# A change to a kernel

A Trainium2 kernel in raw Bass. Each change is traced through the code before it is run; then its result is given, and at the end why.

## The inputs

From the reference program:

~~~python
kernel_name = 'mk_seq_postln_d2_jaxref_r4_35d30b'
~~~

The reference program's inputs, by name, type and shape:

~~~text
L0_attn_hidden_states: float32 [2, 1024, 512]
L0_attn_W_in: float32 [512, 2096]
L0_attn_conv_w: float32 [1056, 4]
L0_attn_conv_b: float32 [1056]
L0_attn_A_log: float32 [16]
L0_attn_D_skip: float32 [16]
L0_attn_dt_bias: float32 [16]
L0_attn_norm_w: float32 [1024]
L0_attn_W_out: float32 [1024, 512]
L0_ffn_weight: float32 [512, 512]
L0_ffn_scale: float32 [512]
L1_attn_w_y: float32 [512, 512]
L1_attn_b_y: float32 [512]
L1_attn_w_x: float32 [512, 512]
L1_attn_b_x: float32 [512]
L1_attn_conv_w: float32 [4, 512]
L1_attn_conv_b: float32 [512]
L1_attn_a_param: float32 [512]
L1_attn_w_ig: float32 [512, 512]
L1_attn_b_ig: float32 [512]
L1_attn_w_ag: float32 [512, 512]
L1_attn_b_ag: float32 [512]
L1_attn_w_out: float32 [512, 512]
L1_attn_b_out: float32 [512]
L1_ffn_gate_w: int32 [2048, 512]
L1_ffn_gate_scale: float32 [2048]
L1_ffn_up_w: int32 [2048, 512]
L1_ffn_up_scale: float32 [2048]
L1_ffn_down_w: int32 [512, 2048]
L1_ffn_down_scale: float32 [512]
~~~

## The kernel

This version passes the check below. Parts that the changes do not touch are left out, as marked.

~~~python
from contextlib import ExitStack
import concourse.bass as bass
from concourse import mybir
P = 128
D = 512
KD = D // P
F32 = mybir.dt.float32
F32R = mybir.dt.float32r
I32 = mybir.dt.int32
ACT = mybir.ActivationFunctionType
ALU = mybir.AluOpType
EPS = 1e-5
# ... lines 13 to 34 left out
        self.sem, self.value = sem, value
    def wait(self, eng, count):
        eng.wait_ge(self.sem, self.value + count)
class Order:
    def __init__(self, eng, sem):
        self.eng, self.sem, self.count = eng, sem, 0
    def __call__(self, ins):
        self.after(self.mark(ins))
    def mark(self, ins):
        self.count += 1
        ins.then_inc(self.sem, 1)
# ... lines 46 to 48 left out
def wait(eng, sem, value):
    if not isinstance(value, int) or value > 0:
        eng.wait_ge(sem, value)
def inverse_root(pool, order, v, powers, out):
    order(pool.tensor_tensor(v, v, powers[:, 0:1].broadcast_to(v.shape), ALU.add))
    return pool.tensor_tensor(out, v, powers[:, 1:2].broadcast_to(v.shape), ALU.pow)
def mamba2(nc, signals, psum, ident, powers, x_in, x_turned, x_out, da_d, c_d, w_x, w_bc, w_gate, w_out, conv, head_terms, d_skip, norm_w, fill, space, following):
    T = 256
    B = 2
    C = T // P
    NT = x_in.shape[0] // (B * C)
    NS = NT * B
    DI = w_x.shape[1]
    M = DI // P
    H = head_terms.shape[0]
    HD = DI // H
    N = 16
    G = 2
    HG = H // G
    R = 2
    Q = 4
    HQ = H // Q
# ... lines 71 to 73 left out
    def sem(name):
        return signals("a_" + name)
    sb = Sbuf(nc, *space)
# ... lines 77 to 87 left out
    L = [sb(f"a_L{j}", [P, H, P], F32) for j in range(C)]
    xdt = sb("a_xdt", [P, C, DI], F32)
    S = sb("a_S", [P, B, G, HQ * HD], F32)
    tmp = sb("a_tmp", [P, G, HQ * HD], F32)
    ex = sb("a_ex", [P, G, T], F32)
    scan_end = sb.at
    wo = (sb("a_woh", [P, M, D], F32R), sb("a_wol", [P, M, D], F32R))
# ... lines 95 to 98 left out
    stage = [sb_y(f"a_stage{i}", [P, 2 * D], F32) for i in range(4)]
    sg = sb("a_sg", [P, M, T], F32)
    xs.append(sb("a_xs1", [P, M, T], F32))
    xr = sb("a_xr", [P, C, D], F32)
# ... lines 103 to 110 left out
    hold = sb("a_hold", [P, 1], F32)
    stats = sb("a_stats", [P, C, 6], F32)
    mv = sb("a_mv", [P, C, 4], F32)
# ... lines 114 to 125 left out
    by_head = slice(Z0, Z0 + H)
# ... lines 127 to 135 left out
    ps_o = (ps_m, psum[:, 6])
# ... lines 137 to 139 left out
    s_x, s_xr, s_st = ([sem(f"{n}{j}") for j in range(C)] for n in ("x", "xr", "st"))
# ... lines 141 to 145 left out
        sem(n) for n in ("xp", "pre", "acc", "xc", "xs", "halo", "xtr", "xdt", "dx"))
# ... lines 147 to 152 left out
        sem(n) for n in ("ya", "yg", "yh", "sq", "yl", "tree", "ssqp", "rv", "rs"))
    s_op, s_res, s_var, s_std, s_done = (sem(n) for n in ("op", "res", "var", "std", "done"))
    s_dve, s_pool, s_act = sem("dve_order"), sem("pool_order"), sem("act_order")
    pieces = [(w_bc.rearrange("(k p) n -> p k n", p=P), wb[0], wb[1], KD, None)]
    for w_dram, w in ((w_x, wx), (w_gate, wg)):
        for p in range(4):
            own = slice(2 * p * P, (2 * p + 2) * P)
            pieces.append((w_dram.rearrange("(k p) n -> p k n", p=P)[:, :, own], w[0][:, :, own], w[1][:, :, own], KD, None))
# ... lines 161 to 165 left out
    def staged(i):
        w, n = pieces[i][1], pieces[i][3]
        if n is None:
            return following[i - NW][0]
        return stage[i % 4][:, 0:n * w.shape[2]].rearrange("p (a n) -> p a n", a=n)
    def chunk(dram, s, j):
        return dram[s % B * NT * C + s // B * C + j]
    def heads(q):
        return slice(q * HQ, (q + 1) * HQ)
    def cols(j):
        return slice(j * P, (j + 1) * P)
    def rows(r):
        return slice(r * 64, (r + 1) * 64)
    def ks(j):
        return slice(j * KD // C, (j + 1) * KD // C)
    def sync(sp, following_stage):
        def load_x(s):
            for j in range(C):
                wait(sp, s_xl, C * (s - 1) + j + 1)
                sp.dma_start(xf[:, ks(j), :], x_turned[s % B * NT + s // B, :, ks(j), :]).then_inc(s_x[j], 16)
# ... lines 186 to 195 left out
        def residual(s):
            for j in range(C):
                wait(sp, s_st[j], 16 * s)
                sp.dma_start(xr[:, j, :], chunk(x_in, s, j)).then_inc(s_xr[j], 16)
        def store(s):
            for j in range(C):
                sp.wait_ge(s_done, C * s + j + 1)
                sp.dma_start(chunk(x_out, s, j), xr[:, j, :]).then_inc(s_st[j], 16)
# ... lines 204 to 248 left out
        for j in range(C):
            sp.wait_ge(s_st[j], 16 * NS)
    def gpsimd(pool, following_stage):
        order = Order(pool, s_pool)
# ... lines 253 to 267 left out
        for r in range(R):
            own = mask[rows(r)]
            pool.affine_select(out=own, in_=own, compare_op=ALU.is_ge, fill=0.0, base=0,
                               pattern=[[-N, HQ]], channel_multiplier=1).then_inc(s_const, 1)
            pool.wait_ge(s_const, 12 + HQ + 2 * r)
            pool.affine_select(out=own, in_=own, compare_op=ALU.is_ge, fill=0.0, base=N - 1,
                               pattern=[[N, HQ]], channel_multiplier=-1).then_inc(s_const, 1)
        pool.wait_ge(s_const, 15 + HQ)
        def tree(n):
            j = n % C
            sq = sg[:, :, cols(j)]
            pool.wait_ge(s_sq, n + 1)
            order(pool.tensor_tensor(sq[:, 0:4], sq[:, 0:4], sq[:, 4:8], ALU.add))
            order(pool.tensor_tensor(sq[:, 0:2], sq[:, 0:2], sq[:, 2:4], ALU.add))
            pool.tensor_tensor(sq[:, 0], sq[:, 0], sq[:, 1], ALU.add).then_inc(s_tree, 1)
# ... lines 283 to 286 left out
        def norm(n):
            j = n % C
            pool.wait_ge(s_var, n + 1)
            order(inverse_root(pool, order, mv[:, j, 1:2], powers, mv[:, j, 2:3]))
            order(pool.tensor_tensor(mv[:, j, 3:4], mv[:, j, 0:1], powers[:, 3:4], ALU.mult))
            pool.tensor_tensor(mv[:, j, 3:4], mv[:, j, 3:4], mv[:, j, 2:3], ALU.mult).then_inc(s_std, 1)
# ... lines 293 to 322 left out
    def scalar(act, following_stage):
        order = Order(act, s_act)
        def high_piece(i):
            _, hi, _, _, m = pieces[i]
            act.wait_ge(s_stage[i % 4], 16 * (i // 4 + 1))
            if m is None:
# ... lines 329 to 361 left out
        def high_y(n):
# ... lines 363 to 367 left out
            act.activation(ygh[j], xs[s % 2][:, :, cols(j)], ACT.Copy).then_inc(s_yh, 1)
        def square(n):
            s, j = n // C, n % C
            act.activation(sg[:, :, cols(j)], xs[s % 2][:, :, cols(j)], ACT.Square, scale=DI ** -0.5).then_inc(s_sq, 1)
# ... lines 372 to 379 left out
        def silu(s, q):
            act.wait_ge(s_xc, M * s + 2 * q + 2)
            own = xs[s % 2][:, 2 * q:2 * q + 2, :]
            act.activation(own, own, ACT.Silu).then_inc(s_xs, 1)
        def tokens(s, q):
# ... lines 385 to 388 left out
            for j in range(C):
                for i in range(HQ):
                    h = q * HQ + i
                    ins = act.activation(xdt[:, j, h * HD:(h + 1) * HD], ps_t[:, q % 2, 2 * j + i // 2, i % 2 * HD:(i % 2 + 1) * HD],
                                         ACT.Copy, scale=dt[:, j, h:h + 1])
            ins.then_inc(s_xdt, 1)
        def skip(s, q):
            act.wait_ge(s_xtr, 4 * s + q + 1)
            for m in (2 * q, 2 * q + 1):
                ins = act.activation(xs[s % 2][:, m, :], xs[s % 2][:, m, :], ACT.Copy, scale=dsk[:, m:m + 1])
            ins.then_inc(s_dx, 1)
# ... lines 400 to 403 left out
        def own_heads(n):
            act.wait_ge(s_stp, n + 1)
            wait(act, s_su, G * n)
            for i in range(HQ):
                ins = act.activation(tmp.rearrange("p g (h d) -> p g h d", h=HQ)[:, :, i, :],
                                     ps_m.rearrange("p (g h d) -> p g h d", g=G, h=HQ)[:, :, i, :], ACT.Copy, scale=mask[:, i:i + 1])
            ins.then_inc(s_stm, 1)
        def normalize(n):
            j = n % C
            act.wait_ge(s_std, n + 1)
            act.activation(xr[:, j, :], xr[:, j, :], ACT.Identity, bias=mv[:, j, 3:4], scale=mv[:, j, 2:3]).then_inc(s_done, 1)
# ... lines 415 to 494 left out
    def vector(dve, following_stage):
        order = Order(dve, s_dve)
        scanned = {}
        def low_piece(i):
            _, hi, lo, _, m = pieces[i]
            dve.wait_ge(s_whi, i + 1)
            if m is None:
                dve.tensor_tensor(lo, staged(i), hi.bitcast(F32), ALU.subtract).then_inc(s_wlo, 1)
            else:
                for k in range(2):
                    ins = dve.scalar_tensor_tensor(out=lo[:, k, :], in0=staged(i)[:, k, :], scalar=nrm[:, m + k:m + k + 1],
                                                   in1=hi[:, k, :].bitcast(F32), op0=ALU.mult, op1=ALU.subtract)
                ins.then_inc(s_wlo, 1)
        def taps(dst, src, vec, done):
            for k in range(3):
                ins = dve.scalar_tensor_tensor(out=dst, in0=src[:, k:k + T], scalar=vec[:, k:k + 1], in1=dst, op0=ALU.mult, op1=ALU.add)
                if k < 2:
                    order(ins)
            ins.then_inc(done, 1)
        def turn(s):
            for j in range(C):
                dve.wait_ge(s_xh, C * s + j + 1)
                dve.tensor_tensor(xtl[:, ks(j), :], xf[:, ks(j), :], xth[:, ks(j), :].bitcast(F32), ALU.subtract).then_inc(s_xl, 1)
# ... lines 518 to 525 left out
        def mean_sq(n):
            j = n % C
            dve.wait_ge(s_sp, n + 1)
            dve.tensor_scalar(rs[:, j, 0:1], ps_q[:, j:j + 1], EPS, None, ALU.add).then_inc(s_rv, 1)
        def residual(n):
# ... lines 531 to 535 left out
            dve.scalar_tensor_tensor(out=out, in0=ps_o[j], scalar=rs[:, j, 1:2], in1=out, op0=ALU.mult, op1=ALU.add).then_inc(s_res, 1)
            dve.wait_ge(s_res, n + 1)
            order(dve.bn_stats(stats[:, j, :], out))
            dve.memset(hold, 0.0)
            dve.bn_aggr(mv[:, j, 0:2], stats[:, j, :]).then_inc(s_var, 1)
        def normalize(n):
            j = n % C
            out = xr[:, j, :]
            dve.wait_ge(s_std, n + 1)
            dve.tensor_scalar(out, out, mv[:, j, 0:1], mv[:, j, 2:3], ALU.subtract, ALU.mult).then_inc(s_done, 1)
        def conv_pair(s, p):
# ... lines 547 to 550 left out
            for k in range(3):
                for m in pair:
# ... lines 553 to 557 left out
                    ins = dve.scalar_tensor_tensor(out=out, in0=xpre[:, m, k:k + T], scalar=cvec[:, m, k:k + 1], in1=out,
                                                   op0=ALU.mult, op1=ALU.add)
                    if k < 2:
                        tapped[m] = order.mark(ins)
                    else:
                        ins.then_inc(s_xc, 1)
        def cumulate(s):
            dve.wait_ge(s_exd, 16 * G * HG * (s + 1))
            for g in range(G):
                for j in range(C):
                    last = order.mark(dve.tensor_tensor_scan(ex[:, g, cols(j)], ex[:, g, cols(j)], zero.broadcast_to([P, P]), 1.0, ALU.mult, ALU.add))
# ... lines 569 to 572 left out
            dve.tensor_tensor(ex, ex, exc.unsqueeze(1).broadcast_to([P, G, T]), ALU.mult).then_inc(s_ex, 1)
        def scan(n, half):
            s, j = n // C, n % C
            if half == 0:
                dve.wait_ge(s_L[j], 16 * s + 16)
                order(dve.memset(L[j][:, :, 0:1], 0.0))
            for q in (2 * half, 2 * half + 1):
                own = L[j][:, heads(q), :].rearrange("p h t -> p (h t)")
                scanned[j] = order.mark(dve.tensor_tensor_scan(own, own, ident4.rearrange("p h t -> p (h t)"), 0.0, ALU.mult, ALU.add))
        def weigh(n):
# ... lines 583 to 586 left out
            dve.tensor_tensor(bw[:, j], btok[:, j, :].unsqueeze(1).broadcast_to([P, H, N]),
                              L[j][:, :, P - 1:P].broadcast_to([P, H, N]), ALU.mult).then_inc(s_bw, 1)
        def mix(n, r):
# ... lines 590 to 592 left out
            own = L[j].rearrange("p (g r h) t -> p g r (h t)", g=G, r=R)[:, :, r, :].rearrange("p g (h t) -> p g h t", h=HQ)
            dve.tensor_tensor(own, own, gs[:, j, :].unsqueeze(1).unsqueeze(1).broadcast_to([P, G, HQ, P]), ALU.mult).then_inc(s_mx, 1)
        def update(n):
# ... lines 596 to 599 left out
            for g in range(G):
                dve.scalar_tensor_tensor(out=S[:, b, g, :], in0=S[:, b, g, :], scalar=et[:, g, j:j + 1], in1=tmp[:, g, :],
                                         op0=ALU.mult, op1=ALU.add).then_inc(s_su, 1)
        def output(n, r):
# ... lines 604 to 606 left out
            own = xs[s % 2].rearrange("p (g r m) t -> p g r m t", g=G, r=R)[:, :, r, :, cols(j)]
            dve.tensor_tensor(own, ps_y[:, r].rearrange("p (g m) t -> p g m t", g=G), own, ALU.add).then_inc(s_ya, 1)
        def gating(n):
            s, j = n // C, n % C
            own = xs[s % 2][:, :, cols(j)]
            dve.wait_ge(s_ya, R * (n + 1))
            dve.wait_ge(s_sg, 4 * (s + 1))
            dve.tensor_tensor(own, own, sg[:, :, cols(j)], ALU.mult).then_inc(s_yg, 1)
        def low(n):
# ... lines 616 to 618 left out
            dve.tensor_tensor(ygl[j], xs[s % 2][:, :, cols(j)], ygh[j].bitcast(F32), ALU.subtract).then_inc(s_yl, 1)
# ... lines 620 to 626 left out
        dve.tensor_scalar(nega, nega, -1.0, None, ALU.mult).then_inc(s_prep, 1)
# ... lines 628 to 705 left out
    def tensor(pe, following_stage):
# ... lines 707 to 712 left out
        def bc(s):
            pe.wait_ge(s_xl, C * s + C)
            wait(pe, s_stm, C * (s - 1) + 1)
            wait(pe, s_res, C * (s - 2) + 1)
            three(ps_m[:, 0:T], lambda i, k: wb[i][:, k, :], lambda c, k: x[c][:, k, :], 0, KD, KD).then_inc(s_bp, 1)
        def turn_steps(s):
            pe.wait_ge(s_dt, s + 1)
            wait(pe, s_gs, s)
            for j in range(C):
                last = pe.transpose(ps_f[:, 256 + j * H:256 + (j + 1) * H], steps[:, cols(j)], ident[by_head, by_head])
            last.then_inc(s_zt, 1)
        def gram(s):
            pe.wait_ge(s_cs, s + 1)
            pe.wait_ge(s_rdt, s + 1)
            for j in range(C):
                pe.transpose(ps_f[:, j * N:(j + 1) * N], bcs[0:N, cols(j)], ident[0:N, 0:N])
            for j in range(C):
                last = pe.matmul(ps_f[:, 256 + j * P:256 + (j + 1) * P], bcs[0:N, cols(j)], cs[:, cols(j)], start=True, stop=True)
            last.then_inc(s_gp, 1)
        def out_proj(n, half):
            s, j = n // C, n % C
            y = (ygh[j], ygl[j])
            if half == 0:
# ... lines 736 to 742 left out
            last = three(ps_o[j], lambda i, k: y[i][:, k, :], lambda c, k: wo[c][:, k, :], 4 * half, 4 * half + 4, M)
            if half:
                last.then_inc(s_op, 1)
        def sum_sq(n):
# ... lines 747 to 750 left out
            pe.matmul(ps_q[:, j:j + 1], sg[:, 0, cols(j)], ones, start=True, stop=True).then_inc(s_sp, 1)
        def x_proj(s, p):
# ... lines 753 to 758 left out
            for half in range(2):
                m = 2 * p + half
                last = three(ps_r[:, p % 2, half, :], lambda i, k: wx[i][:, k, m * P:(m + 1) * P], lambda c, k: x[c][:, k, :], 0, KD, KD)
            last.then_inc(s_xp, 1)
        def x_turn(s, q):
            pe.wait_ge(s_xs, 4 * s + q + 1)
            wait(pe, s_xdt, 4 * s + q - 2 + 1)
            for j in range(C):
                for i in range(2):
                    last = pe.transpose(ps_t[:, q % 2, 2 * j + i, :], xs[s % 2][:, 2 * q + i, cols(j)], ident)
# ... lines 769 to 779 left out
        def state(n):
# ... lines 781 to 783 left out
            if j == 0:
                wait(pe, s_res, C * (s - 1) + 1)
# ... lines 786 to 797 left out
        def scan_out(n):
# ... lines 799 to 804 left out
            wait(pe, s_res, C * s)
            for i in range(2):
                for g in range(G):
                    for r in range(R):
                        last = pe.matmul(ps_y[:, r, 2 * g + i, :], S[rows(r), b, g, i * P:(i + 1) * P], ex[rows(r), g, cols(j)],
# ... lines 810 to 872 left out
    last = {"transposes": (s_xdt, 4 * NS), "projections": (s_sg, 4 * NS), "residual": (s_res, C * NS), "mean_sq": (s_rv, C * NS),
            "gate": (s_gate, 4 * NS), "output": (s_op, C * NS), "low_output": (s_yl, C * (NS - 1)),
            "again": {"small": Again(s_small, 64), "late": Again(s_L[0], 16 * NS), "down": Again(s_L[1], 16 * NS),
                      "x": [Again(s_stage[i], 16 * len(range(i, len(pieces), 4))) for i in range(4)],
                      "st": [Again(s_st[j], 16 * NS) for j in range(C)], "r": [Again(s_xr[j], 16 * NS) for j in range(C)]}}
    split = [(s_wlo, NW + 1 + i) for i in range(len(following))]
    return (sync, gpsimd, scalar, vector, tensor), last, split, (scan_at, scan_end, sb.end, at_xf, at_xs)
def bounded_rg_lru(nc, signals, psum, ident, powers, x_in, x_out, scale, vectors, b_out, W, split, last, spaces, room, ahead):
    T = 256
    B = 2
    C = T // P
    NT = x_in.shape[0] // (B * C)
    NS = B * NT
    M = KD
# ... lines 887 to 889 left out
    def sem(name):
        return signals("c_" + name)
    sb, sb_early, sb_tokens, sb_main = (Sbuf(nc, *space) for space in spaces)
    xb = [None, None]
    room["slot0"] = sb_early.at
    xb[0] = sb_early("c_xb0", [P, C, D], F32)
    room["ob"] = sb_early.at
    ob = sb_early("c_ob", [P, C, D], F32)
# ... lines 898 to 905 left out
    xb[1] = sb("c_xb1", [P, C, D], F32)
    room["scl"] = sb.at
    scl = sb("c_scl", [P, D], F32)
# ... lines 909 to 911 left out
    hold = sb("c_hold", [P, 1], F32)
    stats = sb("c_stats", [P, C, 6], F32)
    mv = sb("c_mv", [P, C, 4], F32)
# ... lines 915 to 931 left out
    xb.append(sb_main("c_xb2", [P, C, D], F32))
    bo = sb_main("c_bo", [P, D], F32)
# ... lines 934 to 936 left out
    ps_o = psum[:, 2:4]
# ... lines 938 to 941 left out
    s_st = [sem(f"st{j}") for j in range(C)]
# ... lines 943 to 946 left out
        sem(n) for n in ("xb", "pre", "edge", "acc", "conv", "cvh", "cvl"))
    s_yp, s_y, s_ig, s_ag, s_gx, s_ga, s_a, s_a2, s_gc, s_one, s_mu, s_hchain = (
        sem(n) for n in ("yp", "y", "ig", "ag", "gx", "ga", "a", "a2", "gc", "one", "mu", "hchain"))
    s_hy, s_hyh, s_hyl, s_bo, s_out, s_res, s_var, s_std, s_ln = (
        sem(n) for n in ("hy", "hyh", "hyl", "bo", "out", "res", "var", "std", "ln"))
    s_dve, s_pool = sem("dve_order"), sem("pool_order")
    def chunk(dram, s, j):
        return dram[s % B * NT * C + s // B * C + j]
    def cols(j):
        return slice(j * P, (j + 1) * P)
# ... lines 957 to 960 left out
    def sync(sp):
        def load_x(s):
            for j in range(C):
                wait(sp, s_ln, C * (s - SLOTS) + j + 1)
                sp.dma_start(slot(s)[:, j, :], chunk(x_in, s, j)).then_inc(s_x[s % SLOTS][j], 16)
        def store(s):
            for j in range(C):
                sp.wait_ge(s_ln, C * s + j + 1)
                sp.dma_start(chunk(x_out, s, j), finished(s)[:, j, :]).then_inc(s_st[j], 16)
# ... lines 970 to 972 left out
        def main(following_stage):
# ... lines 974 to 991 left out
            for j in range(C):
                sp.wait_ge(s_st[j], 16 * NS)
        return {"load_x": load_x, "constants": constants, "main": main}
    def gpsimd(pool):
        order = Order(pool, s_pool)
# ... lines 997 to 999 left out
        def bound(s):
# ... lines 1001 to 1004 left out
            order(pool.tensor_scalar(f, nm, TINY, None, ALU.add))
            order(pool.tensor_tensor(f, f, powers[:, 3:4].broadcast_to([P, C]), ALU.pow))
            pool.wait_ge(s_th, s + 1)
            order(pool.tensor_tensor(f, f, th, ALU.mult))
            order(pool.tensor_tensor(g, f, nrm, ALU.mult))
            order(pool.tensor_scalar(g, g, TINY, None, ALU.max))
            order(pool.tensor_tensor(g, g, powers[:, 3:4].broadcast_to([P, C]), ALU.pow))
            order(pool.tensor_scalar(g, g, LIMIT, 1.0, ALU.mult, ALU.min))
            pool.tensor_tensor(f, f, g, ALU.mult).then_inc(s_f, 1)
# ... lines 1014 to 1017 left out
        def norm(s):
            for j in range(C):
                pool.wait_ge(s_var, C * s + j + 1)
                inverse_root(pool, order, mv[:, j, 1:2], powers, mv[:, j, 2:3]).then_inc(s_std, 1)
        def out_bias(s):
            for j in range(C):
                pool.wait_ge(s_xt, C * s + j + 1)
                pool.tensor_tensor(slot(s)[:, j, :], slot(s)[:, j, :], bo, ALU.add).then_inc(s_bo, 1)
# ... lines 1026 to 1034 left out
        def main(following_stage):
# ... lines 1036 to 1038 left out
            for s in range(NS):
# ... lines 1040 to 1046 left out
                pool.tensor_tensor(gx, gx, cv, ALU.mult).then_inc(s_gc, 1)
# ... lines 1048 to 1056 left out
    def scalar(act):
        def turn_in(s):
            if s == 0:
                act.wait_ge(*last["low_output"])
            for j in range(C):
                act.wait_ge(s_bt, C * s + j + 1)
                act.activation(bxh[:, :, cols(j)], ps_t[:, j], ACT.Copy).then_inc(s_bh, 1)
        def square(s):
            for j in range(C):
                act.wait_ge(s_ob, C * s + j + 1)
                act.activation(ps_o[:, j, :], ob[:, j, :], ACT.Square, accum_out=ssq[:, j:j + 1]).then_inc(s_ssq, 1)
# ... lines 1068 to 1070 left out
        def turn(s):
            for j in range(C):
                act.wait_ge(s_xt, C * s + j + 1)
                act.activation(xth[:, :, cols(j)], ps_t[:, j], ACT.Copy).then_inc(s_xh, 1)
# ... lines 1075 to 1150 left out
    def vector(dve):
        order = Order(dve, s_dve)
        def turn_in(s):
            for j in range(C):
                dve.wait_ge(s_bh, C * s + j + 1)
                dve.tensor_tensor(bxl[:, :, cols(j)], ps_t[:, j], bxh[:, :, cols(j)].bitcast(F32), ALU.subtract).then_inc(s_bl, 1)
        def scaled(s):
            if s == 0:
                dve.wait_ge(s_small, 32)
            for j in range(C):
                dve.wait_ge(s_bm, C * s + j + 1)
                wait(dve, s_st[j], 16 * (s - SLOTS + 1))
                dve.tensor_tensor(ob[:, j, :], ps_o[:, j, :], scl, ALU.mult).then_inc(s_ob, 1)
        def bounded(s):
            dve.wait_ge(s_f, s + 1)
            for j in range(C):
                own = slot(s)[:, j, :]
                dve.wait_ge(s_x[s % SLOTS][j], 16 * (s // SLOTS + 1))
                order(dve.scalar_tensor_tensor(out=own, in0=ob[:, j, :], scalar=f[:, j:j + 1], in1=own, op0=ALU.mult, op1=ALU.add))
                order(dve.bn_stats(bstats[:, j, :], own))
                dve.memset(hold, 0.0)
                dve.bn_aggr(bmv[:, j, 0:2], bstats[:, j, :]).then_inc(s_bvar, 1)
        def bounded_out(s):
            for j in range(C):
                own = slot(s)[:, j, :]
                dve.wait_ge(s_bstd, C * s + j + 1)
                dve.tensor_scalar(own, own, bmv[:, j, 0:1], bmv[:, j, 2:3], ALU.subtract, ALU.mult).then_inc(s_bln, 1)
        def turn(s):
            for j in range(C):
                dve.wait_ge(s_xh, C * s + j + 1)
                dve.tensor_tensor(xtl[:, :, cols(j)], ps_t[:, j], xth[:, :, cols(j)].bitcast(F32), ALU.subtract).then_inc(s_xl, 1)
        def convolve(s):
            dve.wait_ge(s_edge, 2 * s + 1)
            dve.wait_ge(s_acc, M * s + M)
            for k in range(3):
                for m in range(M):
                    ins = dve.scalar_tensor_tensor(out=cv[:, m, :], in0=xpre[:, m, k:k + T], scalar=vec[:, W0 + k, m:m + 1],
                                                   in1=cv[:, m, :], op0=ALU.mult, op1=ALU.add)
                if k < 2:
                    order(ins)
            ins.then_inc(s_conv, 1)
        def low_conv(s):
            dve.wait_ge(s_cvh, s + 1)
            dve.tensor_tensor(cvl, cv, cvh.bitcast(F32), ALU.subtract).then_inc(s_cvl, 1)
        def squared(s):
            dve.wait_ge(s_a, M * s + M)
            own = slice(1, T) if s < B else slice(0, T)
            if s < B:
                dve.wait_ge(s_one, s + 1)
            dve.tensor_tensor(mu[:, :, own], a[:, :, own], a[:, :, own], ALU.mult).then_inc(s_a2, 1)
        def recur(s):
# ... lines 1202 to 1204 left out
            dve.tensor_tensor(gx, gx, mu, ALU.mult).then_inc(s_hchain, 1)
            dve.wait_ge(s_hchain, s + 1)
            for m in range(M):
                ins = dve.tensor_tensor_scan(hs[:, m, :], a[:, m, :], gx[:, m, :], hlast[:, b, m, :], ALU.mult, ALU.add)
            order(ins)
            order(dve.tensor_copy(hlast[:, b], hs[:, :, T - 1:T]))
            dve.wait_ge(s_y, M * s + M)
            dve.tensor_tensor(hs, hs, y, ALU.mult).then_inc(s_hy, 1)
        def low_hy(s):
            dve.wait_ge(s_hyh, s + 1)
            dve.tensor_tensor(hyl, hs, hyh.bitcast(F32), ALU.subtract).then_inc(s_hyl, 1)
        def norm(s):
            for j in range(C):
# ... lines 1218 to 1220 left out
                dve.tensor_tensor(out, ps_o[:, j, :], out, ALU.add).then_inc(s_res, 1)
                dve.wait_ge(s_res, C * s + j + 1)
                order(dve.bn_stats(stats[:, j, :], out))
                dve.memset(hold, 0.0)
                dve.bn_aggr(mv[:, j, 0:2], stats[:, j, :]).then_inc(s_var, 1)
        def norm_out(s):
            for j in range(C):
                out = slot(s)[:, j, :]
                dve.wait_ge(s_std, C * s + j + 1)
                dve.tensor_scalar(finished(s)[:, j, :], out, mv[:, j, 0:1], mv[:, j, 2:3], ALU.subtract, ALU.mult).then_inc(s_ln, 1)
        z = vec[:, AP, :]
        e, u, l, one, q, k8 = (spt[:, i, :] for i in range(6))
        def softplus(part):
            if part == 0:
                dve.wait_ge(s_small, 32)
                dve.scalar_tensor_tensor(out=e, in0=z, scalar=-1.0, in1=z, op0=ALU.mult, op1=ALU.min).then_inc(s_sp, 1)
                dve.wait_ge(s_sp_act, 1)
                dve.tensor_scalar(u, e, 1.0, None, ALU.add).then_inc(s_sp, 1)
                dve.wait_ge(s_sp, 2)
                order(dve.tensor_scalar(one, u, 1.0, None, ALU.is_equal))
            else:
                dve.wait_ge(s_sp_act, 2)
                order(dve.scalar_tensor_tensor(out=q, in0=u, scalar=-1.0, in1=one, op0=ALU.add, op1=ALU.add))
                order(dve.reciprocal(q, q))
                order(dve.tensor_tensor(q, q, l, ALU.mult))
                order(dve.tensor_tensor(q, q, one, ALU.add))
                order(dve.tensor_tensor(q, q, e, ALU.mult))
                order(dve.scalar_tensor_tensor(out=q, in0=z, scalar=0.0, in1=q, op0=ALU.max, op1=ALU.add))
                dve.tensor_scalar(k8, q, -8.0, None, ALU.mult).then_inc(s_sp, 1)
# ... lines 1250 to 1292 left out
    def tensor(pe):
# ... lines 1294 to 1303 left out
        def tokens(ps_x, xh, xl, w, j):
            i = 0
            for k in range(KD):
                for x, wp in ((xh, w[0]), (xh, w[1]), (xl, w[0])):
                    done = pe.matmul(ps_x, x[:, k, cols(j)], wp[:, k, :], start=i == 0, stop=i == 3 * KD - 1)
                    i += 1
            return done
        def bounded(s):
# ... lines 1312 to 1314 left out
            for j in range(C):
                pe.wait_ge(s_bl, C * s + j + 1)
                wait(pe, s_res, C * (s - 3) + j + 1)
                tokens(ps_o[:, j, :], bxh, bxl, W["b"], j).then_inc(s_bm, 1)
# ... lines 1319 to 1325 left out
        def project(ps_x, w, xh, xl, free, arrived, low=None, between=None):
            for q in range(2):
# ... lines 1328 to 1330 left out
                for m in (2 * q, 2 * q + 1):
                    i = 0
                    for wp, x in ((w[0], xh), (w[1], xh), (w[0], xl)):
                        if x is xl and low:
# ... lines 1335 to 1340 left out
        def output(s):
# ... lines 1342 to 1344 left out
            for j in range(C):
                pe.wait_ge(s_ssq, min(C * (s + 2) + j + 1, C * NS))
                tokens(ps_o[:, j, :], hyh, hyl, W["out"], j).then_inc(s_out, 1)
# ... lines 1348 to 1376 left out
                if s + 2 < NS:
                    turn_in(s + 2)
            for m in range(EARLY):
                following_stage["gate_up"](0, m)
            output(NS - 1)
        return {"turn_in": turn_in, "project": bounded, "turn": turn, "main": main}
    uses = {"bounded": (s_bm, C * NS), "x": (s_xb, 2 * NS), "y": (s_yp, 2 * NS), "ig": (s_ig, 2 * NS), "out": (s_out, C * NS),
            "scaled": (s_ob, C * NS), "bounded_out": (s_bln, C * NS), "low_tokens": (s_xl, C * NS), "recurred": (s_hy, NS),
            "bias": (s_bo, C * NS), "gate_a": s_ga, "gate_x": s_gx, "n_gate": M * (NS - 1), "residual": s_res, "n_residual": C * (NS - 1),
            "stored": s_st, "n_stored": 16, "steps": NS, "order": (s_dve, s_pool)}
    return (sync, gpsimd, scalar, vector, tensor), uses
ZERO_POINT = 128.0
def ffn_codes(nc, gate_wt, up_wt):
    half = gate_wt.shape[1] // 2
    start = SBUF_END - 4 * KD * 2 * half
    sb = Sbuf(nc, start, SBUF_END)
    up = sb("d_wu_early_codes", [P, KD, half], I32)
    gate = sb("d_wg_early_codes", [P, KD, half], I32)
    transfers = []
    for k in range(KD):
        transfers.append((gate[:, k, :], gate_wt[k * P:(k + 1) * P, 0:half]))
        transfers.append((up[:, k, :], up_wt[k * P:(k + 1) * P, 0:half]))
    return (start, up, gate, 16 * len(transfers)), transfers
def gated_ffn(nc, signals, psum, ident, powers, x_in, x_out, gate_wt, up_wt, down_wt, gate_scale, up_scale, down_scale, codes, s_codes,
              room, last, early):
    T = 512
    CHUNKS = (0, 2, 1, 3)
    NT = len(CHUNKS)
    C = T // P
    FF = gate_wt.shape[1]
    M = FF // P
    half_ff = FF // 2
    def sem(name):
        return signals("d_" + name)
    def at(name, offset, shape, dtype):
        return Sbuf(nc, offset, SBUF_END)(name, shape, dtype)
    xth = at("d_xth", room["bounded"], [P, KD, T], F32R)
    xtl = at("d_xtl", room["bounded"] + 4 * KD * T, [P, KD, T], F32R)
    wg_late = at("d_wg_late", room["x"], [P, KD, half_ff], F32R)
    wg_late_codes = at("d_wg_late_codes", room["x"], [P, KD, half_ff], I32)
    hh = at("d_hh", room["y"], [P, M, T], F32R)
    hl = at("d_hl", room["scan"], [P, M, T], F32R)
    wd = at("d_wd", room["main"], [P, M, D], F32R)
    wd_codes = at("d_wd_codes", room["main"], [P, M, D], I32)
    wu_late = [at("d_wu_late0", room["mu"], [P, KD - 1, half_ff], F32R), at("d_wu_late1", room["xtl"], [P, 1, half_ff], F32R)]
    wu_late_codes = [at("d_wu_late_codes0", room["mu"], [P, KD - 1, half_ff], I32),
                     at("d_wu_late_codes1", room["xtl"], [P, 1, half_ff], I32)]
    xin = at("d_xin", room["bxh"], [P, C, D], F32)
    sg = at("d_sg", room["ob"], [P, 2, T], F32)
    h32 = at("d_h32", room["xth"], [P, 2, T], F32)
    r = at("d_r", room["slot0"], [P, 2, D], F32)
    tmp = at("d_tmp", room["slot1"], [P, 2, D], F32)
    dsb = at("d_dsb", room["scl"], [P, D], F32)
    sb = Sbuf(nc, room["end"], codes[0])
    gs = sb("d_gs", [P, M], F32)
    us = sb("d_us", [P, M], F32)
# ... lines 1433 to 1438 stand in the diff
    ps_t = psum[:, 0:2].rearrange("p c (k t) -> p c k t", k=KD)
    ps_o = psum[:, 2:4]
    ps_g = psum[:, 4:6]
    ps_u = psum[:, 6:8]
    s_small, s_late, s_down, s_x, s_st, s_r = (last["again"][n] for n in ("small", "late", "down", "x", "st", "r"))
    s_prep, s_prep_down = sem("prep"), sem("prep_down")
    s_xt, s_xh, s_xl = sem("xt"), sem("xh"), sem("xl")
# ... lines 1446 to 1451 stand in the diff
        if m < M // 2:
            pieces.append([(wg_early[:, :, own], codes[2][:, :, own])])
            pieces.append([(wu_early[:, :, own], codes[1][:, :, own])])
        else:
            pieces.append([(wg_late[:, :, own], wg_late_codes[:, :, own])])
            pieces.append([(w[:, :, own], c[:, :, own]) for w, c in zip(wu_late, wu_late_codes)])
    for m in range(0, M, 2):
        pieces.append([(wd[:, m:m + 2, :], wd_codes[:, m:m + 2, :])])
    def columns(m):
        return slice(m % (M // 2) * P, (m % (M // 2) + 1) * P)
    def gate_cols(k, m):
        return (wg_early if m < M // 2 else wg_late)[:, k, columns(m)]
    def up_cols(k, m):
        if m < M // 2:
            return wu_early[:, k, columns(m)]
        return wu_late[k // (KD - 1)][:, k % (KD - 1), columns(m)]
    def chunk(dram, i, c):
        return dram[CHUNKS[i] * C + c]
    def cols(c):
        return slice(c * P, (c + 1) * P)
    def sync(sp):
        def small():
            sp.dma_start(gs, gate_scale).then_inc(s_small.sem, 16)
            sp.dma_start(us, up_scale).then_inc(s_small.sem, 16)
            sp.wait_ge(*last["scaled"])
            sp.dma_start(dsb, down_scale.partition_broadcast(P)).then_inc(s_small.sem, 16)
        def load_x(i):
            if i == 0:
                sp.wait_ge(*last["bounded"])
            for c in range(C):
                wait(sp, s_xt, C * (i - 1) + c + 1)
                sp.dma_start(xin[:, c, :], chunk(x_in, i, c)).then_inc(s_x[c].sem, 16)
        def gate_codes():
            sp.wait_ge(*last["x"])
            for k in range(KD):
                sp.dma_start(wg_late_codes[:, k, :], gate_wt[k * P:(k + 1) * P, half_ff:FF]).then_inc(s_late.sem, 16)
        def up_codes():
            for j in range(len(last["stored"])):
                sp.wait_ge(last["stored"][j], last["n_stored"] * (last["steps"] - 1))
            sp.wait_ge(*last["y"])
            sp.wait_ge(*last["bias"])
            sp.wait_ge(*last["recurred"])
            for k in range(KD):
                sp.dma_start(wu_late_codes[k // (KD - 1)][:, k % (KD - 1), :],
                             up_wt[k * P:(k + 1) * P, half_ff:FF]).then_inc(s_late.sem, 16)
        def down_codes():
            sp.wait_ge(*last["out"])
            for k in range(KD):
                own = slice(k * M // KD, (k + 1) * M // KD)
                sp.dma_start(wd_codes[:, own, :], down_wt.rearrange("(m p) n -> p m n", p=P)[:, own, :]).then_inc(s_down.sem, 16)
        def load_r(i, c):
            n = 2 * i + c // 2
            if n:
                s_st[c % 2].wait(sp, 16 * n)
            sp.dma_start(r[:, c % 2, :], chunk(x_in, i, c)).then_inc(s_r[c % 2].sem, 16)
        def main():
            for i in range(NT):
                if i + 1 < NT:
                    load_x(i + 1)
                if i:
                    load_r(i, 0)
# ... lines 1513 to 1523 stand in the diff
        order = Order(pool, s_pool)
        def low(i, m):
            pool.wait_ge(s_hh, M * i + m + 1)
            pool.tensor_tensor(hl[:, m, :], h32[:, m % 2, :], hh[:, m, :].bitcast(F32), ALU.subtract).then_inc(s_hl, 1)
        def norm(i, c):
            pool.wait_ge(s_var, C * i + c + 1)
            inverse_root(pool, order, mv[:, c % 2, 1:2], powers, mv[:, c % 2, 2:3]).then_inc(s_std, 1)
        def main():
            for i in range(NT):
                for m in range(0 if i else early, M):
                    low(i, m)
                for c in range(C):
                    norm(i, c)
        return {"low": low, "main": main}
    def scalar(act):
        def front(i, parts):
            for c in parts:
                act.wait_ge(s_xt, C * i + c + 1)
                act.activation(xth[:, :, cols(c)], ps_t[:, c % 2], ACT.Copy).then_inc(s_xh, 1)
        def gate(i, m):
            if i == 0 and m == 0:
                s_small.wait(act, 48)
            act.wait_ge(s_g, M * i + m + 1)
            wait(act, s_h, M * i + m - 1)
            act.activation(sg[:, m % 2, :], ps_g[:, m % 2, :], ACT.Silu, scale=gs[:, m:m + 1]).then_inc(s_sg, 1)
        def high(i, m):
            act.wait_ge(s_h, M * i + m + 1)
            act.activation(hh[:, m, :], h32[:, m % 2, :], ACT.Copy).then_inc(s_hh, 1)
        def main():
            for i in range(NT):
                begin = 0 if i else early
                for m in range(begin, M):
                    gate(i, m)
                    if m > begin:
                        high(i, m - 1)
                high(i, M - 1)
                if i + 1 < NT:
                    front(i + 1, (0, 1))
                    front(i + 1, (2, 3))
        return {"front": front, "gate": gate, "high": high, "main": main}
    def vector(dve):
        order = Order(dve, s_dve)
        def convert(n):
            if n < M // 2:
                dve.wait_ge(s_codes, codes[3])
            elif n < M:
                s_late.wait(dve, 32 * KD)
            else:
                s_down.wait(dve, 16 * KD)
            for dst, src in pieces[n]:
                ins = dve.tensor_scalar(dst, src, -ZERO_POINT, None, ALU.add)
            ins.then_inc(s_prep if n < M else s_prep_down, 1)
        def front(i, parts):
            for c in parts:
                dve.wait_ge(s_xh, C * i + c + 1)
                dve.tensor_tensor(xtl[:, :, cols(c)], ps_t[:, c % 2], xth[:, :, cols(c)].bitcast(F32), ALU.subtract).then_inc(s_xl, 1)
        def product(i, m):
            dve.wait_ge(s_sg, M * i + m + 1)
            dve.wait_ge(s_u, M * i + m + 1)
            wait(dve, s_hl, M * i + m - 1)
            dve.scalar_tensor_tensor(out=h32[:, m % 2, :], in0=ps_u[:, m % 2, :], scalar=us[:, m:m + 1],
                                     in1=sg[:, m % 2, :], op0=ALU.mult, op1=ALU.mult).then_inc(s_h, 1)
        def result(i, c):
            y = r[:, c % 2, :]
            dve.wait_ge(s_dn, C * i + c + 1)
            order(dve.tensor_tensor(tmp[:, c % 2, :], ps_o[:, c % 2, :], dsb, ALU.mult))
            s_r[c % 2].wait(dve, 16 * (2 * i + c // 2 + 1))
            dve.tensor_tensor(y, y, tmp[:, c % 2, :], ALU.add).then_inc(s_res, 1)
            dve.wait_ge(s_res, C * i + c + 1)
            order(dve.bn_stats(stats[:, c % 2, :], y))
            dve.memset(hold, 0.0)
# ... lines 1595 to 1600 stand in the diff
                    if i == 0 and 5 <= m < 9:
                        convert(2 * m - 2)
                        convert(2 * m - 1)
                    if i == 0 and m >= 11:
                        for n in {11: (0, 1), 12: (2, 3), 13: (4, 5), 14: (6,), 15: (7,)}[m]:
                            convert(M + n)
                    product(i, m)
                if i + 1 < NT:
                    front(i + 1, range(C))
                if i == 0:
# ... lines 1611 to 1617 stand in the diff
            for c in parts:
                s_x[c].wait(pe, 16 * (i + 1))
                wait(pe, s_xl, C * i + c - 1)
                for k in range(KD):
                    done = pe.transpose(ps_t[:, c % 2, k, :], xin[:, c, k * P:(k + 1) * P], ident)
                done.then_inc(s_xt, 1)
        def gate_up(i, m):
            if i == 0 and m % 2 == 0:
                pe.wait_ge(s_prep, m + 2)
            if m == 0:
                pe.wait_ge(s_xl, C * i + C)
            for out, w, done, used, before in ((ps_g, gate_cols, s_g, s_sg, "gate_a"), (ps_u, up_cols, s_u, s_h, "gate_x")):
                if i == 0 and m < 2:
                    pe.wait_ge(last[before], last["n_gate"] + 2 * m + 2)
                else:
                    pe.wait_ge(used, M * i + m - 1)
                for k in range(KD):
                    for x in (xth, xtl):
                        ins = pe.matmul(out[:, m % 2, :], w(k, m), x[:, k, :],
                                        start=(k == 0 and x is xth), stop=(k == KD - 1 and x is xtl))
                ins.then_inc(done, 1)
        def down(i, c):
            if i == 0 and c < 2:
                pe.wait_ge(last["residual"], last["n_residual"] + c + 1)
            else:
                pe.wait_ge(s_res, C * i + c - 1)
            for m in range(M):
                if c == 0:
                    pe.wait_ge(s_hl, M * i + m + 1)
                for h in (hh, hl):
# ... lines 1648 to 1653 stand in the diff
                    gate_up(i, m)
                    if m == M - 2 and i + 1 < NT:
                        front(i + 1, (0, 1))
                if i == 0:
                    pe.wait_ge(s_prep_down, len(pieces) - M)
                down(i, 0)
# ... lines 1660 to 1666 stand in the diff
    pool.memset(ident, 0.0).then_inc(done, 1)
    pool.wait_ge(done, 1)
    pool.affine_select(out=ident, in_=ident, compare_op=ALU.not_equal, fill=1.0, base=0,
                       pattern=[[-1, P]], channel_multiplier=1).then_inc(done, 1)
def build(nc, x, out, d):
    between = [nc.dram_tensor(f"tokens{i}", x.shape, F32, kind="Internal").ap() for i in range(2)]
    signals = Signals(nc)
    decays = nc.dram_tensor("decays", [8, 2, 16, P], F32, kind="Internal").ap()
    readouts = nc.dram_tensor("readouts", [8, 16, 2 * P], F32, kind="Internal").ap()
    codes, transfers = ffn_codes(nc, d["gate_w"], d["up_w"])
    s_codes = nc.alloc_semaphore(name="d_codes")
    with ExitStack() as ctx:
        psum = ctx.enter_context(nc.psum_tensor("banks", [P, 8, D], F32))[:]
        shared = Sbuf(nc, SBUF_START, SBUF_END)
        ident, powers = shared("ident", [P, P], F32), shared("powers", [P, 4], F32)
        place, W, split, room = Sbuf(nc, shared.at, SBUF_END), {}, [], {}
        scan_at = shared.at + 4 * (2 * KD * (2 * 2 * D + P) + 2 * KD * 2 * P + 2 * D + 8 * (2 * P + 3) + 8 * 2 * P)
        late = Sbuf(nc, scan_at, SBUF_END)
        for n, name in (("b", "weight"), ("x", "w_in1"), ("y", "w_y"), ("ag", "w_ag"), ("ig", "w_ig"), ("out", "w_out1")):
            own = late if n in ("ig", "out") else place
            room[{"b": "bounded"}.get(n, n)] = own.at
            hi = own(f"c_w{n}h", [P, KD, D], F32R)
            raw = Sbuf(nc, own.at, SBUF_END)(f"c_w{n}raw", [P, KD, D], F32)
            W[n] = hi, own(f"c_w{n}l", [P, KD, D], F32R)
            split.append((raw, d[name].rearrange("(k p) n -> p k n", p=P), *W[n]))
        first, last, parts, ends = mamba2(nc, signals, psum, ident, powers, x, d["x_turned"], between[0], decays, readouts, d["w_x"], d["w_bc"], d["w_gate"],
                                          d["w_out0"], d["conv0"], d["head_terms"], d["D_skip"], d["norm_w"], fill_identity,
                                          (shared.at, SBUF_END), split)
        assert ends[0] == scan_at and place.at <= scan_at and late.at <= ends[1]
        room["scan"] = scan_at
        second, last_second = bounded_rg_lru(nc, signals, psum, ident, powers, between[0], between[1], d["scale"], d["vectors"], d["b_out"], W,
                                dict(zip(W, parts)), last, ((place.at, ends[3]), (ends[3], ends[4]), (ends[4], scan_at), (ends[1], codes[0])), room,
                                [(dst, src, s_codes) for dst, src in transfers])
        third = gated_ffn(nc, signals, psum, ident, powers, between[1], out, d["gate_w"], d["up_w"], d["down_w"], d["gate_scale"],
                          d["up_scale"], d["down_scale"], codes, s_codes, room, {**last_second, "again": last["again"]}, EARLY)
        block = ctx.enter_context(nc.Block())
        @block.sync
        def _(sp):
            recurrence, ffn = second[0](sp), third[0](sp)
            first[0](sp, recurrence)
            recurrence["main"](ffn)
            ffn["main"]()
        @block.gpsimd
        def _(pool):
            recurrence, ffn = second[1](pool), third[1](pool)
            first[1](pool, recurrence)
            recurrence["main"](ffn)
            ffn["main"]()
        @block.scalar
        def _(act):
            recurrence, ffn = second[2](act), third[2](act)
            first[2](act, recurrence)
            recurrence["main"](ffn)
            ffn["main"]()
        @block.vector
        def _(dve):
# ... lines 1723 to 1732 left out
def kernel(**inputs):
# ... lines 1734 to 1744 left out
    dram("x", x.reshape(-1, P, D))
# ... lines 1746 to 1748 left out
    gap = np.zeros((D, 32 - n), w_in.dtype)
    dram("w_gate", w_in[:, :di])
    dram("w_x", w_in[:, di:2 * di])
    dram("w_bc", np.concatenate([w_in[:, 2 * di:2 * di + n], gap, w_in[:, 2 * di + n:2 * di + 2 * n], gap,
                                 w_in[:, 2 * di + 2 * n:], np.zeros((D, P - 64 - h), w_in.dtype)], axis=1))
# ... lines 1754 to 1777 left out
~~~

## The check

Each version is built for the chip and then run in the instruction-level simulator with its race detector on. The run must end, and the outputs must be finite and agree with the reference within bounds. A version can fail by a data race, a semaphore race, a deadlock, NaN or inf, wrong values, a read of memory that it has not written, or a refusal by the build. The simulator fills memory that was never written with NaN and refuses most reads of bytes that still belong to an earlier tile.

## Change 1, to the kernel above

~~~diff
--- before.py
+++ after.py
@@ -1433,6 +1433,7 @@
     hold = sb("d_hold", [P, 1], F32)
     stats = sb("d_stats", [P, 2, 6], F32)
     mv = sb("d_mv", [P, 2, 4], F32)
+    half_stats = sb("d_half_stats", [P, 2, 6], F32)
     sb_early = Sbuf(nc, codes[0], SBUF_END)
     wu_early = sb_early("d_wu_early", [P, KD, half_ff], F32R)
     wg_early = sb_early("d_wg_early", [P, KD, half_ff], F32R)
@@ -1446,6 +1447,9 @@
     s_g, s_u, s_sg, s_h, s_hh, s_hl = (sem(n) for n in ("g", "u", "sg", "h", "hh", "hl"))
     s_dn, s_res, s_var, s_std, s_ln = (sem(n) for n in ("dn", "res", "var", "std", "ln"))
     s_dve, s_pool = sem("dve_order"), sem("pool_order")
+    s_half, s_half_res = sem("half"), sem("half_res")
+    def half_cols(half):
+        return slice(half * D // 2, (half + 1) * D // 2)
     pieces = []
     for m in range(0, M, 2):
         own = slice(m % (M // 2) * P, (m % (M // 2) + 2) * P)
@@ -1513,11 +1517,16 @@
                     load_r(i, 1)
                 for c in range(C):
                     sp.wait_ge(s_ln, C * i + c + 1)
-                    sp.dma_start(chunk(x_out, i, c), r[:, c % 2, :]).then_inc(s_st[c % 2].sem, 16)
+                    if (i, c) == (NT - 1, C - 1):
+                        for half in range(2):
+                            sp.wait_ge(s_ln, C * i + c + 1 + half)
+                            sp.dma_start(chunk(x_out, i, c)[:, half_cols(half)], r[:, c % 2, half_cols(half)]).then_inc(s_st[half].sem, 16)
+                    else:
+                        sp.dma_start(chunk(x_out, i, c), r[:, c % 2, :]).then_inc(s_st[c % 2].sem, 16)
                     if c + 2 < C:
                         load_r(i, c + 2)
-            for j in range(2):
-                s_st[j].wait(sp, 16 * NT * C // 2)
+            s_st[0].wait(sp, 16 * (NT * C // 2 + 1))
+            s_st[1].wait(sp, 16 * NT * C // 2)
         return {"small": small, "load_x": load_x, "gate_codes": gate_codes, "up_codes": up_codes, "down_codes": down_codes,
                 "load_r": load_r, "main": main}
     def gpsimd(pool):
@@ -1595,6 +1604,22 @@
             dve.bn_aggr(mv[:, c % 2, 0:2], stats[:, c % 2, :]).then_inc(s_var, 1)
             dve.wait_ge(s_std, C * i + c + 1)
             dve.tensor_scalar(y, y, mv[:, c % 2, 0:1], mv[:, c % 2, 2:3], ALU.subtract, ALU.mult).then_inc(s_ln, 1)
+        def result_by_halves(i, c):
+            y = r[:, c % 2, :]
+            for half in range(2):
+                own = half_cols(half)
+                dve.wait_ge(s_half, half + 1)
+                order(dve.tensor_tensor(tmp[:, half, 0:D // 2], ps_o[:, (c + half) % 2, 0:D // 2], dsb[:, own], ALU.mult))
+                s_r[c % 2].wait(dve, 16 * (2 * i + c // 2 + 1))
+                dve.tensor_tensor(y[:, own], y[:, own], tmp[:, half, 0:D // 2], ALU.add).then_inc(s_half_res, 1)
+                dve.wait_ge(s_half_res, half + 1)
+                order(dve.bn_stats(half_stats[:, half, :], y[:, own]))
+            dve.memset(hold, 0.0)
+            dve.bn_aggr(mv[:, c % 2, 0:2], half_stats).then_inc(s_var, 1)
+            dve.wait_ge(s_std, C * i + c + 1)
+            for half in range(2):
+                dve.tensor_scalar(y[:, half_cols(half)], y[:, half_cols(half)], mv[:, c % 2, 0:1], mv[:, c % 2, 2:3],
+                                  ALU.subtract, ALU.mult).then_inc(s_ln, 1)
         def main():
             for i in range(NT):
                 for m in range(0 if i else early, M):
@@ -1611,7 +1636,10 @@
                     for j in range(len(last["stored"])):
                         dve.wait_ge(last["stored"][j], last["n_stored"] * last["steps"])
                 for c in range(C):
-                    result(i, c)
+                    if (i, c) == (NT - 1, C - 1):
+                        result_by_halves(i, c)
+                    else:
+                        result(i, c)
         return {"convert": convert, "front": front, "product": product, "main": main}
     def tensor(pe):
         def front(i, parts):
@@ -1648,6 +1676,14 @@
                     ins = pe.matmul(ps_o[:, c % 2, :], h[:, m, cols(c)], wd[:, m, :],
                                     start=(m == 0 and h is hh), stop=(m == M - 1 and h is hl))
             ins.then_inc(s_dn, 1)
+        def down_by_halves(i, c):
+            for half in range(2):
+                pe.wait_ge(s_res, C * i + c - 1 + half)
+                for m in range(M):
+                    for h in (hh, hl):
+                        ins = pe.matmul(ps_o[:, (c + half) % 2, 0:D // 2], h[:, m, cols(c)], wd[:, m, half_cols(half)],
+                                        start=(m == 0 and h is hh), stop=(m == M - 1 and h is hl))
+                ins.then_inc(s_half, 1)
         def main():
             for i in range(NT):
                 for m in range(0 if i else early, M):
@@ -1660,7 +1696,10 @@
                 if i + 1 < NT:
                     front(i + 1, (2, 3))
                 for c in range(1, C):
-                    down(i, c)
+                    if (i, c) == (NT - 1, C - 1):
+                        down_by_halves(i, c)
+                    else:
+                        down(i, c)
         return {"front": front, "gate_up": gate_up, "main": main}
     return sync, gpsimd, scalar, vector, tensor
 def fill_identity(pool, ident, done):
~~~

### Trace

1. Hunks in order.
 - SBUF `half_stats` [P, 2, 6] F32 is allocated in `sb`, after `mv`.
 - Semaphores `s_half` and `s_half_res` and the helper `half_cols` are added.
 - In sync `main`, the store of (NT-1, C-1) becomes two DMAs, waiting on `s_ln` and raising `s_st[0]` then `s_st[1]`. The final waits change.
 - Vector gains `result_by_halves`, which touches `tmp`, `ps_o` (banks 2 and 3), `dsb`, `r`, `half_stats`, `mv`, `s_half`, `s_r`, `s_half_res`, `s_var`, `s_std`, `s_ln`.
 - Vector `main` dispatches to it for the last chunk.
 - Tensor gains `down_by_halves`, which touches `ps_o`, `wd`, `hh`, `hl`, `s_res`, `s_half`.
 - Tensor `main` dispatches to it.

2. Constants: `T = 512` gives C = 4, and `CHUNKS` gives NT = 4. The special chunk is (i, c) = (3, 3). `half_cols(0)` is 0*512//2 to 512//2 = 0:256, and `half_cols(1)` is 256:512. Together they cover the row exactly once.

3. Space. `half_stats` costs 48 bytes per partition in the region from `room["end"]` to `codes[0]`. The value of `room["end"]` comes from lines left out, so the sum cannot be formed. The buffer follows `mv` in a bump allocation, so it does not overlay the other small tiles.

4. Semaphores. Both new names are unused in the printed `d_` lists. The `Signals` class is left out. By a rough estimate the printed names across the three layers stay below the 256 on the core, of which some are reserved, so two more likely fit, although the exact total is not visible.

5. Can PE half 0 overwrite a bank still being read? It writes `ps_o[:, (3 + 0) % 2, 0:D // 2]`, bank 3, after `pe.wait_ge(s_res, C * i + c - 1 + half)` = 12+3-1 = 14. `s_res` reaches 14 at the add of result(3, 1). That add comes after `order(dve.tensor_tensor(tmp..., ps_o[:, 1, :], ...))`, which waited for the last read of bank 3. The bank is free.

6. Half 1 writes `ps_o[:, 0, 0:256]`, bank 2, after `s_res` >= 15. The fifteenth increment is the add of result(3, 2), whose PSUM read of bank 2 had already been awaited. The intuitive worry is that bank 2 was just used by down(3, 2), and this wait covers it.

7. Do PE and DVE meet in one bank during the halves? DVE reads bank 3 after `s_half` >= 1 while PE writes bank 2. DVE reads bank 2 only after `s_half` >= 2, which is raised by the last matmul of half 1. PE never returns to bank 3. The Trainium skill's PSUM page requires two engines to be kept off the same bank and quadrant; here they occupy different banks, so no collision is found.

8. Accumulation. Each half opens with `start=(m == 0 and h is hh)` and ends with stop at m = 15, `hl`. Under the zero-region rule in the skill's PSUM page, start clears a whole bank's bits. The groups are in different banks and no group is open in either, so nothing is lost. Each output has 256 fp32 columns, within one bank. The moving operand `wd[:, m, half_cols(half)]` is F32R [128, 256] and the stationary operand `h[:, m, cols(3)]` is 128 columns, the same types as in `down`.

9. Are `hl` and `hh` complete? `down_by_halves` has no `s_hl` wait, but down(3, 0) precedes it in the PE stream and waits for `s_hl` >= 16*3+m+1 at every m. No later tile i = 4 overwrites them. `wd` was covered by the `s_prep_down` wait at i = 0.

10. The missing `s_dn` increment: `down_by_halves` never raises it, leaving it at 15. `result_by_halves` waits on `s_half`, and the only printed `s_dn` wait is in `result`, called up to (3, 2), which needs 15. Likewise `s_res` stops at 15, and the largest wait is 15. Neither leaves a waiter behind.

11. DVE half 0: the product goes to `tmp[:, 0, 0:256]`. Its previous reader was the add of result(3, 2), waited through `dve.wait_ge(s_res, 15)`. Half 1 writes `tmp[:, 1, 0:256]`, last read by result(3, 1), also waited. The multiply has one PSUM and one SBUF input, which is legal, and `dsb[:, own]` selects the matching output columns.

12. Residual row: `s_r[1].wait(dve, 16 * (6 + 1 + 1))` = 128. Loads on `s_r[1]` are c = 1 and c = 3 for four tiles, eight in all, giving 128. load_r(3, 3) is issued at c = 1 because `c + 2 < C`. It waits for `s_st[1]` >= 16*7, and seven odd stores have then been issued: six from tiles 0 to 2, plus (3, 1). The repeated wait in half 1 passes at once.

13. Same-engine reads after writes. The product is awaited by `order`. The add into `y[:, own]` raises `s_half_res`, awaited as half+1 (1, then 2). `order(dve.bn_stats(half_stats[:, half, :], y[:, own]))` awaits each statistic, so both rows of `half_stats` are written and complete before `bn_aggr`. The Trainium skill warns that DRAIN does not protect such a read; here semaphores do.

14. Does `bn_aggr` combine correctly? The source is `half_stats`, [P, 2, 6], two records over 256 elements each, against one record in `result`. Equal counts combine to the row mean and variance if the instruction aggregates all records. The Trainium skill does not say what input shape it takes. Two packed contiguous records are its natural input, and the destination is the same two-wide `mv[:, 1, 0:2]`. Some doubt remains only about operand form.

15. `mv[:, 1]` handshake: `s_var` goes to 16, Pool norm(3, 3) waits for 16 and raises `s_std` to 16, and DVE waits for 16. The pool's earlier use of slot 1 ended before `s_std` = 14, which result(3, 1) awaited.

16. Final normalise. Two `tensor_scalar` instructions on disjoint halves raise `s_ln` to 16, then 17. SP waits 16, 16 again, stores columns 0:256, waits 17, stores 256:512. While the first DMA reads its half, DVE writes the other, so no bytes are shared.

17. Drain totals. `s_st[0]`: eight even-chunk stores plus half 0 = 9, awaited as 16*(8+1) = 144. `s_st[1]`: seven full odd stores plus half 1 = 8, awaited as 128. The stores of (3, 2) and half 0 may be in flight together on `s_st[0]`. The skill's DMA page warns about intermediate values in that case, but the only wait afterwards asks for the complete total. The last intermediate wait, 112 in load_r(3, 2), happens before either was issued.

18. Deadlock check. PE half 1 needs result(3, 2)'s add, which needs down(3, 2), earlier on PE. DVE half 0 needs PE half 0 and load_r(3, 3), whose waits step 12 traced. Pool needs only `s_var`. The chain has no cycle.

19. Weighing: no race, count error or stale read was found. The riskiest new access is PE's half 1 write into bank 2, closed by `pe.wait_ge(s_res, C * i + c - 1 + half)` at 15. Remaining doubt lies in the three-dimensional `bn_aggr` source and the unseen space and semaphore totals. The forecast is a pass.

Verdict before the run: it passes the check (chance of passing: 91 in 100).

### Result

The version passed the check. It also gave the right result on a Trainium2 chip.

## Why change 1 passed

A near version failed with a data race:

~~~text
PsumBankConflict: PSUM bank conflict (core 0): DVE READ(banks) and the earlier PE WRITE(banks) both use PSUM bank 2, partitions 0-31, and nothing orders them: the earlier instruction is PE instruction #6278 and engine DVE is only synchronized with PE instructions through #6272.
Prior Instruction I-13693 :  PE Matmult out=[dt.float32@banks_set+1024:[[4096, 128], [1, 256]]] in=[dt.float32r@d_wd_165_set+1024:[[8192, 128], [1, 256]], dt.float32r@d_hl_164_set+1408:[[8192, 128], [1, 128]]] start_tensor_calc=False stop_tensor_calc=False tile_size=(128, 128) tile_position=(0, 0) 
[cut]
~~~

From that version to this one:

~~~diff
--- before.py
+++ after.py
@@ -1610,5 +1610,5 @@
                 own = half_cols(half)
                 dve.wait_ge(s_half, half + 1)
-                order(dve.tensor_tensor(tmp[:, half, 0:D // 2], ps_o[:, half, 0:D // 2], dsb[:, own], ALU.mult))
+                order(dve.tensor_tensor(tmp[:, half, 0:D // 2], ps_o[:, (c + half) % 2, 0:D // 2], dsb[:, own], ALU.mult))
                 s_r[c % 2].wait(dve, 16 * (2 * i + c // 2 + 1))
                 dve.tensor_tensor(y[:, own], y[:, own], tmp[:, half, 0:D // 2], ALU.add).then_inc(s_half_res, 1)
@@ -1682,5 +1682,5 @@
                 for m in range(M):
                     for h in (hh, hl):
-                        ins = pe.matmul(ps_o[:, half, 0:D // 2], h[:, m, cols(c)], wd[:, m, half_cols(half)],
+                        ins = pe.matmul(ps_o[:, (c + half) % 2, 0:D // 2], h[:, m, cols(c)], wd[:, m, half_cols(half)],
                                         start=(m == 0 and h is hh), stop=(m == M - 1 and h is hl))
                 ins.then_inc(s_half, 1)
~~~

The easiest place to break is the PSUM bank of half 0. `down_by_halves` waits for `C * i + c - 1 + half`, which is 14 for half 0 and 15 for half 1. `s_res` at 14 proves that result(3, 1) has read `ps_o[:, 1]`, bank 3. At 15 it proves that result(3, 2) has read `ps_o[:, 0]`, bank 2. The index `(c + half) % 2` sends half 0 to bank 3 and half 1 to bank 2, so each wait matches its bank.

The near version wrote `ps_o[:, half, 0:D // 2]`, so half 0 went to bank 2 after only 14. The message's matmul shows this: output offset 1024 is bank 2, `d_wd` at 1024 is m = 2 with columns 0:256, and `d_hl` at 1408 is m = 2 with `cols(3)`. The message does not print the DVE instruction; it is likely the product of result(3, 2), ordered only behind down(3, 2).

The rule comes from the message and from the PSUM page: two engines on one bank and quadrant must be ordered. On a chip such an overlap can raise a collision error and return wrong data. The near version on a chip: not run.

The trace in hindsight. Steps 5 and 6 decided it: they pair bank 3 with 14 and bank 2 with 15, and step 7 keeps the two halves apart. Recounted, `s_r[1]` reaches 128, `s_ln` reaches 17, and the final waits are 144 and 128; those of `s_r` and `s_st` count from the base value that `Again` adds in `wait`.

Step 3 rested on the unprinted `room["end"]`, and step 4 on the unprinted `Signals` and an estimated count. Step 14 guessed that `bn_aggr` merges two records. The result settles that the version fits, that the semaphores suffice, and that the [P, 2, 6] source gives correct values both in the simulator and on the chip.

To carry over. When a chunk is split into parts over rotating PSUM banks, pair each part's bank index with the exact count it waits for, and check that this count proves the last read of that same bank; with the waits used here, the rotation must continue from the preceding chunk.
